# A change to a kernel

A Trainium2 kernel in raw Bass. Each change is traced through the code before it is run; then its result is given, and at the end why.

## The inputs

From the reference program:

~~~python
kernel_name = 'mk_recurrent_d1_jaxref_r8_8d5eb6'
~~~

The reference program's inputs, by name, type and shape:

~~~text
L0_attn_hidden_states: float32 [2, 1024, 512]
L0_attn_W_in: float32 [2048, 512]
L0_attn_conv_w: float32 [1024, 4]
L0_attn_conv_b: float32 [1024]
L0_attn_W_x: float32 [64, 1024]
L0_attn_W_dt: float32 [1024, 32]
L0_attn_b_dt: float32 [1024]
L0_attn_A_log: float32 [1024, 16]
L0_attn_D: float32 [1024]
L0_attn_W_out: float32 [512, 1024]
L0_ffn_gate_w: float32 [512, 8]
L0_ffn_expert_w: float32 [8, 512, 512]
~~~

## The kernel

This version passes the check below. Parts that the changes do not touch are left out, as marked.

~~~python
from contextlib import ExitStack
import concourse.bass as bass
from concourse import mybir
F32 = mybir.dt.float32
I32 = mybir.dt.int32
ALU = mybir.AluOpType
ACT = mybir.ActivationFunctionType
AX_X = mybir.AxisListType.X
P = 128
BATCH, SEQ, H = 2, 1024, 512
D_IN, N, K, R, E = 1024, 16, 4, 32, 8
TOK = BATCH * SEQ
TC = 512
NCH = TOK // TC
PER_ROW = SEQ // TC
NT = D_IN // P
HK = H // P
TT = TC // P
NG = 4
NQ = N // NG
CH = P // NG
NR = P // CH
UNITS = NR * NQ
SSM = R + 2 * N
ONES_ROW = 64
RMS_EPS, LN_EPS = 1e-6, 1e-5
LNEXP, SILU = "natural_log_exp_and_others", "silu_and_others"
TILES = NCH * NT
QUADS = NQ * TILES
RING = 4
LAST_NORMS = 12
VECTOR_TURNS = (7, 8, 9)
WARM = 26
REP = 16 * NR
RT = SEQ // P
SLOTS = 2 * RT + E - 1
ROWS = SLOTS * P
CONSTS = 2 * P + SLOTS + RT + P + BATCH * (E + 1)
POOL_QUADS = {n: (0, 1, 2) if 7 <= n < 14 else (0, 1, 2, 3) for n in range(TILES) if 2 <= n % (PER_ROW * NT) < 14}
POOL_QUADS.update({14: (2, 3), 15: (0, 1), 18: (0, 1, 2), 24: (0, 1, 2), 30: (0,)})
SLOT_STEPS = ({2: (0, 1), 3: (2, 3), 4: (4, 5), 5: (6, 7), 6: (8, 9), 7: (10, 11), 8: (12, None), 9: (13, 14), 10: (15, 16), 11: (17, 18), 12: (19, 20), 13: (21, 22)},
              {2: (None, 0), 3: (1, 2), 4: (3, 4), 5: (5, 6), 6: (7, 8), 7: (9, 10), 8: (11, 12), 9: (13, 14), 10: (15, 16), 11: (17, 18), 12: (19, 20), 13: (21, 22)})
CLEARS = {n: (4 * (n - 1), min(4 * n, SLOTS)) for n in range(1, 7)}
TAKES = [6, 7, 8, 9, 10, 11, 12, 13]
PUTS = {(0, 3): (0, 3), (1, 0): (3, 6), (1, 1): (6, 8)}
PUTS.update({(n + (n < 13), 0 if n < 13 else 3): (RT + i, RT + i + 1) for i, n in enumerate(TAKES)})
VECTOR_LOG = (0, 1, 2, 3, 4, 5, 7, 8, 10, 11, 12, 16, 17, 18, 19, 21, 23, 24, 26, 27, 28, 29, 31)
EARLY_X = {3: 1, 4: 3, 5: 5, 6: 7}
STEPS_AMONG_SCANS = (1, 3, 5, 10, 15, 19, 21, 26, 27, 29)
GATE_BEHIND = (3, 5, 9, 10, 15, 18, 19, 21, 25, 26, 27, 29, 30)
SILU_SOON = (24, 25, 26, 27, 28, 29, 30)
LATE_X = {2: 0, 3: 2, 4: 4, 5: 6}
def act_turns(k):
    return sum(j not in VECTOR_TURNS for j in range(k))
def vector_turns(k):
    return k - act_turns(k)
def pe_log(k):
    return 2 <= k < TILES and k not in VECTOR_LOG
def pe_logs(k):
    return sum(pe_log(j) for j in range(k))
def slots_at(c, t):
    return SLOT_STEPS[c // PER_ROW].get(NT * (c % PER_ROW) + t, (None, None))
def early_x(c, t):
    return EARLY_X.get(t) if c < NCH - 1 else None
def late_x(c, t):
    return LATE_X.get(t) if c < NCH - 1 else None
def split_out(c, t):
    if c % PER_ROW == 0:
        return None
    if c == NCH - 1:
        return t if t < TT else None
    return 2 * t if t < TT // 2 else None
def whole_out(c, t):
    return 2 * t + 1 if c % PER_ROW and c < NCH - 1 and t < TT // 2 else None
def pool_pairs(m):
    return sum(on_pool(k) for k in range(m))
def on_pool(m):
    return m % NQ in POOL_QUADS.get(m // NQ, ())
def dve_pairs(m):
    return m - pool_pairs(m)
def kept_states(m):
    c, rest = divmod(m, NQ * NT)
    kept = 2 * NQ * NT * ((c + 1) // 2)
    return kept + (2 * rest if c % PER_ROW < PER_ROW - 1 else 0)
def scan_moe(nc, x, wx_in, wg_in, wdt_in, wxp, wring, gate_w, means, a_log, conv_w, conv_b, d_skip,
             route_consts, bc_dram, xn_rows, xnT_rows, slot_x, slot_rows, s_rows, out):
    with ExitStack() as ctx:
        def sb(name, *shape, dtype=F32):
            return ctx.enter_context(nc.sbuf_tensor(name, [P, *shape], dtype))
        def ps(name, *shape):
            return ctx.enter_context(nc.psum_tensor(name, [P, *shape], F32))
        def sem(name):
            return ctx.enter_context(nc.semaphore(name))
# ... lines 94 to 96 left out
        rep = sb("rep", 2, NR, 2, TC)
# ... lines 98 to 112 left out
        dtu = sb("dtu", 2, TC)
        dt, u = dtu[:, 0, :], dtu[:, 1, :]
        dt_in = sb("dt_in", TC)
        x_slot = sb("x_slot", 2, H)
        xT_slot = sb("xT_slot", HK, P)
        y_slot = sb("y_slot", H)
        zeros = sb("zeros", H)
        state = sb("state", NT * UNITS)
        a_neg = sb("a_neg", NT * UNITS)
        cw, cb, dsk = sb("cw", NT * K), sb("cb", NT), sb("dsk", NT)
        ident = sb("ident", P)
        stack = sb("stack", CH)
        diag = sb("diag", P)
        rows = sb("rows", 2 * 16, dtype=I32)
        row1, row2 = rows[:, 0:16], rows[:, 16:32]
        p1, p2 = sb("p1", 16), sb("p2", 16)
        e_row = sb("e_row", BATCH * SLOTS, dtype=I32)
        w_gate = x_slot[:, 1, 0:HK * CH].rearrange("p (k e) -> p k e", k=HK)
        spare = [moe[:, i, :] for i in range(TT)]
        ident_i, stats, mv = spare[0][:, 0:P], spare[1][:, 0:96], spare[1][:, 96:128]
# ... lines 133 to 142 left out
        before, ones, slot_no = consts[:, 0:P], consts[:, P:2 * P], consts[:, 2 * P:2 * P + SLOTS]
# ... lines 144 to 148 left out
        over = spare[2][:, 256:384].rearrange("p (g j) -> p g j", j=RT)
        logit_T, past = x_slot[:, 0, :], x_slot[:, 0, 0:BATCH * SLOTS * (E - 1)].rearrange("p (b j e) -> p b j e", j=SLOTS, e=E - 1)
        x_in = rep[:, :, :, :, :].rearrange("p a r k t -> p (a r k) t")
        x_w = drive[:, 0:2, :, :].rearrange("p s r t -> p (s r) t")
        later_xnT = xy[:, 1, :, :].rearrange("p (c k) t -> p c k t", k=HK)
        sc = ps("sc_ps", NR, TC)
        y_ps, x_ps, dt_ps, f_ps = ps("y_ps", TC), ps("x_ps", TC), ps("dt_ps", TC), ps("f_ps", TC)
        pos, count = f_ps[:, 0:P], f_ps[:, P:P + BATCH * E]
# ... lines 157 to 162 left out
        def x_bank(j):
            return (x_ps[:, :], sc[:, 2, :], sc[:, 3, :])[j % 3] if j < NT else x_ps[:, :]
        def padded(j):
            if j >= NT or j % 3 == 0:
                return x_pad[:, :]
            return drive[:, 1 + j % 3, 0:2, :].rearrange("p r t -> p (r t)")[:, 0:TC + K - 1]
        def first_rows(c, i):
            return moe[:, i, :] if c < NCH - 1 else xy[:, 0, i, :]
        def staged(k, s):
            if k < RT:
                return w_ring[:, k // HK, k % HK, :] if s else w_out[:, k, :]
            return moe[:, 2 * (k % 2) + s, :]
        def out_bank(c, i):
            if c < NCH - 1:
                return x_ps[:, :] if i % 2 == 0 else f_ps[:, :]
            return (x_ps[:, :], dt_ps[:, :], f_ps[:, :], sc[:, 0, :])[i]
        def gate_bank(c, t):
            return x_ps if t == NT - 1 and c < NCH - 1 else dt_ps
        def ssm_bank(c):
            return dt_ps if c == 0 else x_ps
        def mean_bank(c):
            return x_ps if c == 0 else dt_ps
        def residual(c, i):
            return w_ring[:, 1, i, :] if c < NCH - 1 else xnT[:, 0, i, :]
        def turn_bank(k):
            return (sc[:, 0, :], sc[:, 1, :], y_ps[:, :], f_ps[:, :])[k % 4]
        def turned(k):
            c, j = divmod(k, TT)
            to = xnT[:, c, :, :] if c < 2 else later_xnT[:, c - 2, :, :]
            return to[:, :, P * j:P * (j + 1)], turn_bank(k).rearrange("p (k t) -> p k t", k=HK)
        def turns_done(eng, count):
            eng.wait_ge(tr_ev, act_turns(count))
            if vector_turns(count):
                eng.wait_ge(tr_dv, vector_turns(count))
        def xn_part(c, h):
            return xnT[:, c, h, :] if c < 2 else later_xnT[:, c - 2, h, :]
# ... lines 199 to 207 left out
        s_c = [sem(f"s_c{q}") for q in range(NQ)]
        s_rep = [[sem(f"s_rep{a}_{h}") for h in range(2)] for a in range(2)]
        s_wo = sem("s_wo")
        s_stage, s_xnT = sem("s_stage"), sem("s_xnT")
# ... lines 212 to 219 left out
        xn_ok = sem("xn_ok")
        tr_mm, tr_ev, tr_dv = sem("tr_mm"), sem("tr_ev"), sem("tr_dv")
        rs_ok = sem("rs_ok")
        lgT_mm, lgT_ok, lg_mm = sem("lgT_mm"), sem("lgT_ok"), sem("lg_mm")
# ... lines 224 to 226 left out
        zero_ok = sem("zero_ok")
        s_zero, s_xn = [sem(f"s_zero{b}") for b in range(BATCH)], sem("s_xn")
        s_take, s_scat = [sem(f"s_take{s}") for s in range(3)], [sem(f"s_scat{s}") for s in range(3)]
        s_gx = [sem(f"s_gx{s}") for s in range(2)]
# ... lines 231 to 244 left out
        relu_ok, w_ok, log_mm = sem("relu_ok"), sem("w_ok"), sem("log_mm")
        sp_ok, dt_ok, dt_cp = sem("sp_ok"), sem("dt_ok"), sem("dt_cp")
        decay_ok, drive_ok, scan_ok = sem("decay_ok"), sem("drive_ok"), sem("scan_ok")
        state_ok = sem("state_ok")
        first_half = sem("first_half")
# ... lines 250 to 260 left out
        def column(t, q, r):
            return t * UNITS + q * NR + r
        def low_done(eng, m):
            if on_pool(m):
                eng.wait_ge(pool_ok, pool_pairs(m + 1))
            else:
                eng.wait_ge(low_ok, dve_pairs(m + 1))
        def drives_done(eng, count):
            eng.wait_ge(drive_ok, count)
        def rows_put(eng, b):
            if b == 0:
                eng.wait_ge(s_scat[2], 16 * 2 * RT)
                return
            for s in range(2):
                eng.wait_ge(s_scat[s], 16 * RT)
        def rep_landed(eng, k):
            for h in range(2):
                eng.wait_ge(s_rep[k % 2][h], REP // 2 * (k // 2 + 1))
        @block.sync
        def _(sp):
# ... lines 281 to 292 left out
            def load_w_g(n):
                if n:
                    sp.wait_ge(g_mm, n)
                sp.dma_start(w_g[:, :, :], wg_in[n % NT]).then_inc(s_wg, 16)
            def load_w_x(j):
                if j > NT:
                    sp.wait_ge(x_mm, j)
                sp.dma_start(w_x[:, :, :], wx_in[j % NT]).then_inc(s_wx, 16)
# ... lines 301 to 303 left out
            def clear_slots(b, lo, hi):
                sp.dma_start(slot_x[b].rearrange("(p j) h -> p j h", p=P)[:, lo:hi, :],
                             zeros[:, :].rearrange("p (o h) -> p o h", o=1).broadcast_to([P, hi - lo, H])).then_inc(s_zero[b], 16)
            sp.wait_ge(zero_ok, 1)
            clear_slots(0, 0, SLOTS)
            for k in range(16):
                sp.wait_ge(xn_ok, k + 1)
                sp.dma_start(xn_rows[P * k:P * (k + 1), :], x_in[:, k, :]).then_inc(s_xn, 16)
            def stage_xnT():
                for c in range(2, NCH):
                    turns_done(sp, TT * (c + 1))
                    sp.dma_start(xnT_rows[c - 2], later_xnT[:, c - 2, :, :]).then_inc(s_stage, 16)
            def take_first():
                sp.dma_start(w_out[:, :, :], xn_rows[0:P * RT, :].rearrange("(k p) h -> p k h", p=P)).then_inc(s_take[2], 16)
            def take_rows(k):
                if k == RT:
                    sp.wait_ge(prob_ok, 1)
                elif k >= RT + 2:
                    sp.wait_ge(s_scat[k % 2], 32 * ((k - RT) // 2))
                for s in range(2):
                    sp.dma_start(staged(k, s), xn_rows[P * k:P * (k + 1), :]).then_inc(s_take[k % 2], 16)
            def load_slot(b, j):
                if j >= SLOTS:
                    return
                m = SLOTS * b + j
                if j == 0:
                    rows_put(sp, b)
                if m >= 2:
                    sp.wait_ge(xt_mm, m - 1)
                sp.dma_start(x_slot[:, m % 2, :], slot_x[b][P * j:P * (j + 1), :]).then_inc(s_gx[m % 2], 16)
            def load_expert(b, j):
                if j >= SLOTS:
                    return
                if j >= 2:
                    sp.wait_ge(f_mm, SLOTS * b + j - 1)
                row = sp.value_load(e_row[0:1, SLOTS * b + j:SLOTS * b + j + 1], min_val=0, max_val=P * (E - 1))
                sp.dma_start(w_ring[:, j % 2, :, :], w_rows[bass.ds(row, P), :, :]).then_inc(s_wr[j % 2], 16)
            def load_xnT(c):
                sp.wait_ge(g_mm, NT * (c - 1))
                sp.wait_ge(s_stage, 16 * (NCH - 2))
                sp.dma_start(xnT[:, c % 2, :, :], xnT_rows[c - 2]).then_inc(s_xnT, 16)
            def spread(k):
                sp.wait_ge(dt_ok, k + 1)
                sp.wait_ge(dt_cp, k + 1)
                if k >= 2:
                    sp.wait_ge(decay_ok, UNITS * (k - 1))
                    drives_done(sp, NQ * (k - 1))
                for r in range(NR):
                    rows = dtu[CH * r:CH * (r + 1), :, :].rearrange("c k (o t) -> c o (k t)", o=1)
                    sp.dma_start(rep[:, k % 2, r, :, :].rearrange("p k t -> p (k t)"),
                                 rows.broadcast_to([CH, NG, 2 * TC])).then_inc(s_rep[k % 2][r // 2], 16)
            def store_rows(c):
                sp.wait_ge(dtin_ok, c + 1)
                sp.dma_start(bc_dram[c], dt_in[R:R + 2 * N, :]).then_inc(s_bc0, 16)
            def spread_rows(c, q, k, dst, done):
                rows = bc_dram[c, k:k + N, :].rearrange("(o g q) t -> q o g t", o=1, q=NQ)[q]
                sp.dma_start(dst[:, q, :], rows.broadcast_to([CH, NG, TC])).then_inc(done[q], 16)
            def spread_b(c, q):
                if q == 0:
                    sp.wait_ge(s_bc0, 16 * (c + 1))
                if c:
                    drives_done(sp, NQ * (NT * c - 1) + q + 1)
                spread_rows(c, q, 0, b_all, s_b)
            def spread_c(c, q):
                if c:
                    m = NQ * (NT * c - 1) + q
                    low_done(sp, m)
                    sp.wait_ge(high_ok, m + 1)
                spread_rows(c, q, N, c_all, s_c)
            def store(c, i):
                k = TT * c + i
                if c < NCH - 1:
                    sp.wait_ge(o_add, k + 1)
                else:
                    sp.wait_ge(last_add, i + 1)
                sp.dma_start(out_t[k], first_rows(c, i)).then_inc(s_out[i], 16)
            def load_kept(c):
                b = c // PER_ROW
                sp.wait_ge(f_mm, SLOTS * (b + 1))
                sp.wait_ge(s_keep, 16 * TT * (b + 1))
                sp.dma_start(w_ring[:, 0, :, :], s_rows[b].rearrange("(i p) h -> p i h", p=P)).then_inc(s_s, 16)
            def load_residual(c):
                rows = x[TC * c:TC * (c + 1), :].rearrange("(i p) h -> p i h", p=P)
                if c == NCH - 1:
                    sp.wait_ge(g_mm, NT * c)
                    sp.dma_start(xnT[:, 0, :, :], rows).then_inc(s_res[c], 16)
                    return
                if c % PER_ROW:
                    sp.wait_ge(o_add, TT * c)
                sp.dma_start(w_ring[:, 1, :, :], rows).then_inc(s_res[c], 16)
            store_rows(0)
            spread_b(0, 0)
            sp.wait_ge(s_xn, 16 * 16)
            sp.wait_ge(tr_mm, 16)
            spread(0)
            spread_c(0, 0)
            for q in range(1, NQ):
                spread_b(0, q)
                spread_c(0, q)
            take_first()
            stage_xnT()
            for n in range(TILES):
                c, t = divmod(n, NT)
                b, even = c // PER_ROW, c % PER_ROW == 0
                first_slot, second_slot = slots_at(c, t)
                if n == 4:
                    rows_put(sp, 0)
                    for half in range(2):
                        sp.dma_start(w_out[:, HK * half:HK * (half + 1), :], wring[E + half]).then_inc(s_wo, 16)
                chunk_end = t == NT - 1 and c < NCH - 1
                if not even and t == NT - 2:
                    load_kept(c - 1)
                    load_residual(c - 1)
                if c == NCH - 1 and t == NT - 2:
                    load_residual(c)
                if chunk_end:
                    store_rows(c + 1)
                    for q in range(NQ - 1):
                        spread_b(c + 1, q)
                    spread_c(c + 1, 0)
                if c and t == 0:
                    spread_c(c, 2)
                    spread_c(c, 3)
                if early_x(c, t) is not None and early_x(c, t) < NT - 1:
                    load_w_x(NT * (c + 1) + early_x(c, t) + 1)
                if n + 1 < TILES:
                    spread(n + 1)
                    load_w_g(n + 1)
                if even and t == 1:
                    if c:
                        sp.wait_ge(kept_mul, TT * b)
                        load_residual(c - 1)
                    load_slot(b, 0)
                    load_expert(b, 0)
                if even and t == 2:
                    if c:
                        load_w_x(NT * (c + 1) + late_x(c, t) + 1)
                        sp.wait_ge(o_add, TT * c)
                    load_slot(b, 1)
                    load_expert(b, 1)
                if c and t == 1 and c + 1 < NCH:
                    load_xnT(c + 1)
                if n in CLEARS:
                    clear_slots(1, *CLEARS[n])
                if n in TAKES:
                    take_rows(RT + TAKES.index(n))
                if first_slot is not None:
                    load_slot(b, first_slot + 2)
                    load_expert(b, first_slot + 2)
                if chunk_end:
                    spread_b(c + 1, NQ - 1)
# ... lines 455 to 473 left out
        def _(pool):
# ... lines 475 to 479 left out
            def put_rows(lo, hi):
                for k in range(lo, hi):
                    b = k // RT
                    if k == 0:
                        pool.wait_ge(slot_ok, 1)
                    if k % RT == 0:
                        pool.wait_ge(s_zero[b], 16 * len(CLEARS) if b else 16)
                    pool.wait_ge(scaled, 2 * (k + 1))
                    for s, row in enumerate((row1, row2)):
                        pool.indirect_dma_start(slot_x[b][:, :], bass.IndirectOffsetOnAxis(ap=row[:, k:k + 1], axis=0),
                                                staged(k, s), None).then_inc(s_scat[k % 2 if b else 2], 16)
# ... lines 491 to 503 left out
            def add_second(c):
                b = c // PER_ROW
                for i in range(TT):
                    pool.wait_ge(s_pair[c % 2][i], 16 * (2 * (c // 2) + 1))
                    pool.indirect_dma_start(first_rows(c, i), None, slot_rows[b][:, :],
                                            bass.IndirectOffsetOnAxis(ap=row2[:, TT * c + i:TT * c + i + 1], axis=0),
                                            compute_op=ALU.add).then_inc(s_pair[c % 2][i], 16)
            def drives(m):
# ... lines 512 to 519 left out
                if t == 0:
                    pool.wait_ge(s_b[q], 16 * (c + 1))
                pool.tensor_tensor(drive[:, m % RING, :, :], rep[:, n % 2, :, 1, :],
                                   b_all[:, q:q + 1, :].broadcast_to([P, NR, TC]), ALU.mult).then_inc(drive_ok, 1)
            def low_products(m):
                n, q = divmod(m, NQ)
                if not on_pool(m):
                    return
                c, t = divmod(n, NT)
                pool.wait_ge(scan_ok, NR * m + 2)
                if c % PER_ROW < PER_ROW - 1:
                    pool.wait_ge(state_ok, kept_states(m) + 1)
                if t == 0:
                    pool.wait_ge(s_c[q], 16 * (c + 1))
                pool.tensor_tensor(drive[:, m % RING, 0:2, :], drive[:, m % RING, 0:2, :],
                                   c_all[:, q:q + 1, :].broadcast_to([P, 2, TC]), ALU.mult).then_inc(pool_ok, 1)
            def multiply_kept(c, lo, hi):
                b = c // PER_ROW
                pool.wait_ge(s_s, 16 * (b + 1))
                for i in range(lo, hi):
                    pool.wait_ge(moe_ok, TT * c + i + 1)
                    pool.tensor_tensor(moe[:, i, :], w_ring[:, 0, i, :], moe[:, i, :], ALU.mult).then_inc(kept_mul, 1)
            def add_residual(c, i):
                b = c // PER_ROW
                if c % PER_ROW:
                    pool.wait_ge(o_mul, TT * b + i + 1)
                else:
                    pool.wait_ge(kept_mul, TT * b + i + 1)
                pool.wait_ge(s_res[c], 16)
                pool.tensor_tensor(moe[:, i, :], moe[:, i, :], residual(c, i), ALU.add).then_inc(o_add, 1)
# ... lines 550 to 557 left out
            for h in range(2):
                pool.wait_ge(s_rep[0][h], REP // 2)
                pool.tensor_tensor(drive[:, 0, 2 * h:2 * h + 2, :], rep[:, 0, 2 * h:2 * h + 2, 1, :],
                                   b_all[:, 0:1, :].broadcast_to([P, 2, TC]), ALU.mult).then_inc(drive_ok if h else first_half, 1)
            drives(1)
            for n in range(TILES):
# ... lines 564 to 608 left out
        def _(act):
# ... lines 610 to 613 left out
            def link(ins):
                links[0] += 1
                ins.then_inc(act_link, 1)
                act.wait_ge(act_link, links[0])
            def copy_transposed(tiles):
                for k in tiles:
                    act.wait_ge(tr_mm, k + 1)
                    act.copy(*turned(k)).then_inc(tr_ev, 1)
            def copy_x(j):
                c, t = divmod(j, NT)
                kept = j - 2 if j < NT else j
                if kept > 0:
                    act.wait_ge(conv_ok, kept)
                    act.wait_ge(halo_ok, kept)
                pad = halo[:, t, :] if c % PER_ROW else no_halo[:, :]
                act.activation(padded(j)[:, 0:K - 1], pad, ACT.Copy).then_inc(pad_ok, 1)
                act.wait_ge(x_mm, j + 1)
                act.copy(padded(j)[:, K - 1:], x_bank(j)).then_inc(x_ev, 1)
                act.wait_ge(pad_ok, j + 1)
                act.wait_ge(x_ev, j + 1)
                act.activation(x_bank(j), padded(j)[:, 0:TC], ACT.Identity, scale=cw[:, t * K:t * K + 1],
                               bias=cb[:, t:t + 1]).then_inc(tap_ok, 1)
                act.activation(halo[:, t, :], padded(j)[:, TC:TC + K - 1], ACT.Copy).then_inc(halo_ok, 1)
            def silu_x(j):
                c, t = divmod(j, NT)
                act.wait_ge(conv_ok, j + 1)
                act.activation(xy[:, c % 2, t, :], xy[:, c % 2, t, :], ACT.Silu).then_inc(x_ok, 1)
# ... lines 641 to 661 left out
            def exponent(k):
                act.wait_ge(dt_mm, k + 1)
                if k:
                    act.wait_ge(dt_ok, k)
                act.activation(t_e[:, :], dt_ps[:, :], ACT.Abs).then_inc(abs_ok, 1)
                act.wait_ge(abs_ok, k + 1)
                act.activation(t_e[:, :], t_e[:, :], ACT.Exp, scale=-1.0).then_inc(exp_ok, 1)
                if pe_log(k):
                    act.activation(dt_ps[:, :], dt_ps[:, :], ACT.Relu).then_inc(relu_ok, 1)
            def logarithm(k):
                act.wait_ge(exp_ok, k + 1)
                act.activation(t_w[:, :], t_e[:, :], ACT.Identity, bias=1.0).then_inc(w_ok, 1)
                act.activation(t_l[:, :], t_e[:, :], ACT.Ln, bias=1.0).then_inc(ln_ok, 1)
                if pe_log(k):
                    act.wait_ge(w_ok, k + 1 + pe_logs(k))
                    act.activation(t_w[:, :], t_w[:, :], ACT.Identity, scale=-1.0, bias=1.0).then_inc(w_ok, 1)
            def softplus(k):
                exponent(k)
                logarithm(k)
            def keep_dt(k):
                act.wait_ge(dt_ok, k + 1)
                if k:
                    rep_landed(act, k - 1)
                act.copy(dt, dt_ps[:, :]).then_inc(dt_cp, 1)
            def keep_states(m, h):
                n, q = divmod(m, NQ)
                c, t = divmod(n, NT)
                if c % PER_ROW == PER_ROW - 1:
                    return
                lo = column(t, q, 2 * h)
                if h == 0 and on_pool(m):
                    last = drive[:, m % RING, 0:2, TC - 1]
                else:
                    last = sc[:, 2 * h:2 * h + 2, TC - 1]
                act.activation(state[:, lo:lo + 2], last, ACT.Copy).then_inc(state_ok, 1)
            def decays(m, h):
                n, q = divmod(m, NQ)
                if n >= TILES:
                    return
                t = n % NT
                if m:
                    if h:
                        act.wait_ge(high_ok, m)
                    elif on_pool(m - 1):
                        act.wait_ge(scan_ok, NR * (m - 1) + 2)
                    else:
                        act.wait_ge(low_ok, dve_pairs(m))
                    keep_states(m - 1, h)
                    if (m - 1) // (NQ * NT) % PER_ROW < PER_ROW - 1:
                        act.wait_ge(state_ok, kept_states(m - 1) + h + 1)
                if q == 0:
                    act.wait_ge(s_rep[n % 2][h], REP // 2 * (n // 2 + 1))
                for r in (2 * h, 2 * h + 1):
                    lo = column(t, q, r)
                    act.activation(sc[:, r, :], rep[:, n % 2, r, 0, :], ACT.Exp,
                                   scale=a_neg[:, lo:lo + 1]).then_inc(decay_ok, 1)
            def copy_slot_T(b, j):
                if j is None:
                    return
                m = SLOTS * b + j
                act.wait_ge(xt_mm, m + 1)
                if m:
                    act.wait_ge(f_mm, m)
                act.copy(xT_slot[:, :, :], f_ps[:, :].rearrange("p (k t) -> p k t", k=HK)).then_inc(xt_ev, 1)
            def copy_slot_y(b, j):
                if j is None:
                    return
                m = SLOTS * b + j
                act.wait_ge(f_mm, m + 1)
                if m:
                    act.wait_ge(s_ys, 16 * m)
                act.copy(y_slot[:, :], f_ps[:, :]).then_inc(f_ev, 1)
            def store_slot(b, j):
                if j is None:
                    return
                m = SLOTS * b + j
                act.wait_ge(f_ev, m + 1)
                act.dma_start(slot_rows[b][P * j:P * (j + 1), :], y_slot[:, :]).then_inc(s_ys, 16)
            def copy_out(c, i):
                act.wait_ge(o_mm, TT * c + i + 1)
                k = TT * (c // PER_ROW) + i
                if k:
                    act.wait_ge(s_keep, 16 * k)
                else:
                    act.wait_ge(s_zero[0], 16)
                    act.wait_ge(s_zero[1], 16 * len(CLEARS))
                act.copy(zeros[:, :], x_ps[:, :]).then_inc(s_ev, 1)
            def store_out(c, i):
                b = c // PER_ROW
                act.wait_ge(s_ev, TT * b + i + 1)
                act.dma_start(s_rows[b][P * i:P * (i + 1), :], zeros[:, :]).then_inc(s_keep, 16)
            def diagonal(n):
                if n:
                    act.wait_ge(skip_mm, n)
                act.activation(diag[:, :], ident[:, :], ACT.Copy, scale=dsk[:, n % NT:n % NT + 1]).then_inc(diag_ok, 1)
            def silu_gate(n):
                c, t = divmod(n, NT)
                act.wait_ge(g_mm, n + 1)
                if n:
                    act.wait_ge(gated, n)
                act.activation(gate[:, :], gate_bank(c, t)[:, :], ACT.Silu).then_inc(g_ok, 1)
            def scale_rows(lo, hi):
                for k in range(lo, hi):
                    if k == 0:
                        act.wait_ge(prob_ok, 1)
                    if k < RT:
                        act.wait_ge(s_take[2], 16)
                    else:
                        act.wait_ge(s_take[k % 2], 32 * ((k - RT) // 2 + 1))
                    for s, prob in ((1, p2), (0, p1)):
                        act.activation(staged(k, s), staged(k, 0 if k < RT else s), ACT.Copy,
                                       scale=prob[:, k:k + 1]).then_inc(scaled, 1)
            def silu_moe(c, lo, hi):
                for i in range(lo, hi):
                    act.wait_ge(s_pair[c % 2][i], 32 * (c // 2 + 1))
                rows = moe[:, lo:hi, :] if c < NCH - 1 else xy[:, 0, lo:hi, :]
                act.activation(rows, rows, ACT.Silu).then_inc(moe_ok, hi - lo)
            def rms(c):
                act.wait_ge(ssm_mm, c + 1)
                if c:
                    act.wait_ge(dt_ok, NT * c)
                act.activation(t_e[0:SSM, :], ssm_bank(c)[0:SSM, :], ACT.Square).then_inc(sq_ok, 1)
            def rms_root(c):
                act.wait_ge(mean_mm, c + 1)
                link(act.activation(t_w[0:SSM, :], mean_bank(c)[0:SSM, :], ACT.Ln, bias=eps[0:SSM, 0:1]))
                act.activation(t_w[0:SSM, :], t_w[0:SSM, :], ACT.Exp, scale=-0.5).then_inc(ssm_r, 1)
            rms(0)
            act.preload_act_table_set(LNEXP)
            rms_root(0)
            copy_transposed(range(10, 16))
            softplus(0)
            act.wait_ge(lgT_mm, 1)
            act.copy(logit_T[:, :], f_ps[:, :]).then_inc(lgT_ok, 1)
            keep_dt(0)
            softplus(1)
            act.wait_ge(a_ok, 1)
            decays(0, 0)
            decays(0, 1)
            act.wait_ge(lg_d, 1)
            act.activation(weight, weight, ACT.Exp).then_inc(lg_e, 1)
            for n in range(TILES):
                c, t = divmod(n, NT)
                m = NQ * n
                b, even = c // PER_ROW, c % PER_ROW == 0
                first_slot, second_slot = slots_at(c, t)
                left_slot = slots_at((n - 1) // NT, (n - 1) % NT)[1] if n else None
                early, late, left = early_x(c, t), late_x(c, t), late_x(c, t - 1)
                chunk_end = t == NT - 1 and c < NCH - 1
                rms_tile = t == NT - 2 and c < NCH - 1
                if n:
                    decays(m, 1)
                if chunk_end:
                    softplus(n + 1)
                elif t < NT - 1:
                    keep_dt(n + 1)
                copy_slot_y(b, left_slot)
                diagonal(n)
                store_slot(b, left_slot)
                decays(m + 1, 0)
                if t and whole_out(c, t - 1) is not None:
                    copy_out(c - 1, whole_out(c, t - 1))
                    store_out(c - 1, whole_out(c, t - 1))
                if chunk_end:
                    keep_dt(n + 1)
                if early is not None:
                    copy_x(NT * (c + 1) + early)
                decays(m + 1, 1)
                copy_slot_T(b, first_slot)
                if n in SILU_SOON:
                    act.preload_act_table_set(SILU)
                    silu_gate(n)
                    act.preload_act_table_set(LNEXP)
                decays(m + 2, 0)
                if n not in SILU_SOON:
                    act.preload_act_table_set(SILU)
                    if left is not None:
                        silu_x(NT * (c + 1) + left)
                    if early is not None:
                        silu_x(NT * (c + 1) + early)
                    silu_gate(n)
                    if (c and even and t == 1) or (not even and t == NT - 1):
                        silu_moe(c - 1, 0, TT)
                    act.preload_act_table_set(LNEXP)
                decays(m + 2, 1)
                copy_slot_y(b, first_slot)
                store_slot(b, first_slot)
                if n == 0:
                    scale_rows(0, 2)
                decays(m + 3, 0)
# ... lines 851 to 874 left out
        def _(dve):
            links = [0]
            def link(ins):
                links[0] += 1
                ins.then_inc(dve_link, 1)
                dve.wait_ge(dve_link, links[0])
            def newton(v, r, t):
                link(dve.tensor_tensor(t, v, r, ALU.mult))
                link(dve.tensor_tensor(t, t, r, ALU.mult))
                link(dve.tensor_scalar(t, t, -0.5, 1.5, ALU.mult, ALU.add))
                link(dve.tensor_tensor(r, r, t, ALU.mult))
# ... lines 886 to 889 left out
            def spreads(g):
                if g:
                    dve.wait_ge(s_x[g], 16 * TT)
                for k in range(g * TT, (g + 1) * TT):
                    if g == 0:
                        dve.wait_ge(s_x0[k], 16)
                    dve.bn_stats(stats[:, k, :], x_in[:, k, :]).then_inc(dve_link, 1)
                    links[0] += 1
            def variances(lo, hi):
                dve.wait_ge(dve_link, links[0])
                for k in range(lo, hi):
                    dve.bn_aggr(mv[:, k, :], stats[:, k, :]).then_inc(dve_link, 1)
                    links[0] += 1
                dve.wait_ge(dve_link, links[0])
                dve.tensor_scalar(nv[:, lo:hi], mv[:, lo:hi, 1], LN_EPS, None, ALU.add).then_inc(ln_v, 1)
            def normalise(tiles):
                for k in tiles:
                    dve.tensor_scalar(x_in[:, k, :], x_in[:, k, :], mv[:, k, 0:1], nr[:, k:k + 1],
                                      ALU.subtract, ALU.mult).then_inc(xn_ok, 1)
            def roots(count, lo, hi):
                dve.wait_ge(ln_r, count)
                newton(nv[:, lo:hi], nr[:, lo:hi], nt_[:, lo:hi])
# ... lines 912 to 915 left out
            dve.wait_ge(id_ok, 1)
            link(dve.tensor_reduce(stack[:, :], ident[:, :].rearrange("p (c g) -> p c g", g=NG), AX_X, ALU.add))
            dve.sem_inc(stack_ok, 1)
            per_chunk, per_row, by_expert = "p (c j) e -> p c j e", "p (b j) e -> p b j e", "p (b e j) -> p b j e"
            def route_ranks():
                dve.wait_ge(lg_mm, 1)
                link(dve.tensor_copy(logit[:, :, :].rearrange(per_chunk, j=TT),
                                     y_ps[:, :].rearrange("p (j c f) -> p c j f", c=NCH, f=CH)[:, :, :, 0:E]))
                dve.tensor_reduce(m1, logit[:, :, :], AX_X, ALU.max).then_inc(dve_link, 1)
                dve.tensor_tensor(beats, logit[:, :, :].rearrange("p t (o e) -> p t o e", o=1).broadcast_to([P, 16, E, E]),
                                  logit[:, :, :].rearrange("p t (f o) -> p t f o", o=1).broadcast_to([P, 16, E, E]),
                                  ALU.is_ge).then_inc(dve_link, 1)
                links[0] += 2
                dve.wait_ge(dve_link, links[0])
                for f in range(E - 1):
                    dve.tensor_tensor(beats[:, :, f, f + 1:], logit[:, :, f + 1:],
                                      logit[:, :, f:f + 1].broadcast_to([P, 16, E - 1 - f]), ALU.is_gt).then_inc(dve_link, 1)
                    links[0] += 1
                dve.wait_ge(dve_link, links[0])
# ... lines 935 to 941 left out
                dve.tensor_tensor(weight.rearrange(by_expert, e=E, j=RT), logit[:, :, :].rearrange(per_row, j=RT),
                                  m1.rearrange("p (b j o) -> p b j o", b=BATCH, o=1).broadcast_to([P, BATCH, RT, E]),
                                  ALU.subtract).then_inc(lg_d, 1)
                link(dve.tensor_tensor(second, both, first, ALU.subtract))
            def route_rows():
                dve.wait_ge(pos_mm, 1)
                link(dve.memset(tiles[:, :, 0:1], 0.0))
                link(dve.tensor_tensor(over, count.rearrange("p (g o) -> p g o", o=1).broadcast_to([P, BATCH * E, RT]),
                                       steps.rearrange("p (o j) -> p o j", o=1).broadcast_to([P, BATCH * E, RT]), ALU.is_gt))
                link(dve.tensor_reduce(tiles[:, :, 1:], over.rearrange("p (b e) j -> p b e j", e=E), AX_X, ALU.add))
                for to in (tile0, tile1):
# ... lines 953 to 956 left out
                for b in range(BATCH):
                    part = pos.rearrange("p (b e j) -> p b e j", e=E, j=RT)[:, b, :, :]
                    link(dve.tensor_tensor(row_of.rearrange("p (b e j) -> p b e j", e=E, j=RT)[:, b, :, :], part,
                                           tile0[:, b, 0:E].rearrange("p (e o) -> p e o", o=1).broadcast_to([P, E, RT]), ALU.add))
                    dve.tensor_tensor(past[:, b, :, :], tile1[:, b:b + 1, 1:E].broadcast_to([P, SLOTS, E - 1]),
                                      slot_no.rearrange("p (j o) -> p j o", o=1).broadcast_to([P, SLOTS, E - 1]),
                                      ALU.is_le).then_inc(dve_link, 1)
                    links[0] += 1
                dve.wait_ge(dve_link, links[0])
                link(dve.tensor_tensor(sel, picks, row_of.rearrange("p (o s) -> p o s", o=1).broadcast_to([P, 2, P]), ALU.mult))
                dve.tensor_reduce(row_ps.rearrange("p (g j) -> p g j", j=RT), sel.rearrange("p k (b e j) -> p (k b) j e", b=BATCH, j=RT), AX_X, ALU.add).then_inc(dve_link, 1)
                dve.tensor_reduce(e_no, past.rearrange("p b j e -> p (b j) e"), AX_X, ALU.add).then_inc(dve_link, 1)
                links[0] += 2
                dve.wait_ge(dve_link, links[0])
                dve.tensor_scalar(rows[:, :], row_ps, float(P), None, ALU.mult).then_inc(dve_link, 1)
                dve.tensor_scalar(e_row[:, :], e_no, float(P), None, ALU.mult).then_inc(dve_link, 1)
                links[0] += 2
                dve.wait_ge(dve_link, links[0])
                dve.sem_inc(slot_ok, 1)
            def route_weights():
                dve.wait_ge(lg_e, 1)
                link(dve.tensor_tensor(sel, picks, weight.rearrange("p (o s) -> p o s", o=1).broadcast_to([P, 2, P]), ALU.mult))
                link(dve.tensor_reduce(e_both.rearrange("p k (b j) -> p (k b) j", j=RT), sel.rearrange("p k (b e j) -> p (k b) j e", b=BATCH, j=RT),
                                       AX_X, ALU.add))
                link(dve.tensor_reduce(r1, e_both.rearrange("p k t -> p t k"), AX_X, ALU.add))
                link(dve.reciprocal(r1, r1))
                link(dve.tensor_tensor(p1[:, :], e1, r1, ALU.mult))
                dve.tensor_tensor(p2[:, :], e2, r1, ALU.mult).then_inc(prob_ok, 1)
# ... lines 985 to 998 left out
            def convolve(j):
                for k in range(1, K):
                    tap(j, k)
# ... lines 1002 to 1016 left out
            for k in VECTOR_TURNS:
                dve.wait_ge(tr_mm, k + 1)
                dve.tensor_copy(*turned(k)).then_inc(tr_dv, 1)
            def times_x(k):
                c, t = divmod(k, NT)
                if pe_log(k):
                    dve.wait_ge(log_mm, pe_logs(k + 1))
                else:
                    dve.wait_ge(sp_ok, k + 1 - pe_logs(k))
                dve.wait_ge(x_ok, k + 1)
                if k:
                    rep_landed(dve, k - 1)
                dve.tensor_tensor(u, dt_ps[:, :], xy[:, c % 2, t, :], ALU.mult).then_inc(dt_ok, 1)
            def larger_part(k):
                dve.wait_ge(ln_ok, k + 1)
                dve.scalar_tensor_tensor(out=dt_ps[:, :], in0=dt_ps[:, :], scalar=0.0, in1=t_e[:, :],
                                         op0=ALU.max, op1=ALU.add).then_inc(part_ok, 1)
            def less_rounding(k):
                dve.wait_ge(part_ok, 2 * (k - pe_logs(k)) + 1)
                dve.scalar_tensor_tensor(out=dt_ps[:, :], in0=t_w[:, :], scalar=-1.0, in1=dt_ps[:, :],
                                         op0=ALU.add, op1=ALU.subtract).then_inc(part_ok, 1)
            def plus_log(k):
                dve.wait_ge(part_ok, 2 * (k - pe_logs(k)) + 2)
                dve.tensor_tensor(dt_ps[:, :], t_l[:, :], dt_ps[:, :], ALU.subtract).then_inc(sp_ok, 1)
            def step_sizes(k):
                larger_part(k)
                less_rounding(k)
                plus_log(k)
                times_x(k)
            def scan(m, r):
# ... lines 1047 to 1050 left out
                elif m == 0 or r == 0:
                    drives_done(dve, m + 1)
                follows = c % PER_ROW > 0
                if follows:
                    dve.wait_ge(state_ok, kept_states(m - NQ * NT) + r // 2 + 1)
                lo = column(t, q, r)
                to = drive[:, m % RING, r, :] if r < 2 and on_pool(m) else sc[:, r, :]
                dve.wait_ge(decay_ok, NR * m + r + 1)
                dve.tensor_tensor_scan(to, sc[:, r, :], drive[:, m % RING, r, :],
                                       state[:, lo:lo + 1] if follows else 0.0,
                                       ALU.mult, ALU.add).then_inc(scan_ok, 1)
            def products(m, h):
                n, q = divmod(m, NQ)
                c, t = divmod(n, NT)
                dve.wait_ge(scan_ok, NR * m + 2 * h + 2)
                if t == 0:
                    dve.wait_ge(s_c[q], 16 * (c + 1))
                dve.tensor_tensor(drive[:, m % RING, 2 * h:2 * h + 2, :], sc[:, 2 * h:2 * h + 2, :],
                                  c_all[:, q:q + 1, :].broadcast_to([P, 2, TC]),
                                  ALU.mult).then_inc(high_ok if h else low_ok, 1)
            def low_product(m):
                if not on_pool(m):
                    products(m, 0)
            def gate_tile(n):
                c, t = divmod(n, NT)
                dve.wait_ge(sum_ok, NQ * (n + 1))
                dve.wait_ge(g_ok, n + 1)
                dve.tensor_tensor(xy[:, c % 2, t, :], y_ps[:, :], gate[:, :], ALU.mult).then_inc(gated, 1)
            def out_tile(c, i):
                k = TT * c + i
                dve.wait_ge(o_mm, k + 1)
                dve.wait_ge(moe_ok, k + 1)
                dve.tensor_tensor(first_rows(c, i), out_bank(c, i), first_rows(c, i), ALU.mult).then_inc(o_mul, 1)
            def add_residual_last(i):
                c = NCH - 1
                dve.wait_ge(o_mul, TT * (c // PER_ROW) + i + 1)
                dve.wait_ge(s_res[c], 16)
                dve.tensor_tensor(first_rows(c, i), first_rows(c, i), residual(c, i), ALU.add).then_inc(last_add, 1)
            def rms(c):
                dve.wait_ge(ssm_r, c + 1)
                r, mean, tmp = t_w[0:SSM, :], mean_bank(c)[0:SSM, :], t_l[0:SSM, :]
                link(dve.scalar_tensor_tensor(out=mean, in0=mean, scalar=RMS_EPS, in1=r, op0=ALU.add, op1=ALU.mult))
                link(dve.tensor_tensor(mean, mean, r, ALU.mult))
                link(dve.scalar_tensor_tensor(out=tmp, in0=mean, scalar=-3.0, in1=r, op0=ALU.add, op1=ALU.mult))
                if c:
                    dve.wait_ge(s_bc0, 16 * c)
                    dve.wait_ge(dt_mm, NT * c)
                dve.scalar_tensor_tensor(out=dt_in[0:SSM, :], in0=tmp, scalar=-0.5, in1=ssm_bank(c)[0:SSM, :],
                                         op0=ALU.mult, op1=ALU.mult).then_inc(dtin_ok, 1)
# ... lines 1100 to 1203 left out
        def _(pe):
            pe.wait_ge(id_ok, 1)
            def transposes(tiles):
                for k in tiles:
                    pe.wait_ge(xn_ok, k + 1)
                    if k >= 4:
                        turns_done(pe, k - 3)
                    for h in range(HK):
                        last = pe.transpose(turn_bank(k)[:, P * h:P * (h + 1)], x_in[:, k, P * h:P * (h + 1)],
                                            ident[:, :])
                    last.then_inc(tr_mm, 1)
            def router_logits():
                for h in range(HK):
                    for c in range(NCH):
                        last = pe.matmul(f_ps[CH * c:CH * (c + 1), :], w_gate[:, h, :],
                                         xn_part(c, h), start=(h == 0), stop=(h == HK - 1))
                last.then_inc(lgT_mm, 1)
            def turn_logits():
                pe.wait_ge(lgT_ok, 1)
                for j in range(TT):
                    last = pe.transpose(y_ps[:, P * j:P * (j + 1)], logit_T[:, P * j:P * (j + 1)], ident[:, :])
                last.then_inc(lg_mm, 1)
            def count_pairs():
                pe.wait_ge(pick_ok, 1)
                pe.matmul(pos, before, both, start=True, stop=False)
                pe.matmul(pos, ones, so_far, start=False, stop=True)
                pe.matmul(count, ones, so_far.rearrange("p (g j) -> p g j", j=RT)[:, :, RT - 1],
                          start=True, stop=True).then_inc(pos_mm, 1)
            def project_x(j, w):
                c, t = divmod(j, NT)
                for h in range(HK):
                    last = pe.matmul(x_bank(j), w(h), xnT[:, c % 2, h, :],
                                     start=(h == 0), stop=(h == HK - 1))
                last.then_inc(x_mm, 1)
# ... lines 1238 to 1252 left out
            def add_ssm(c, t):
                pe.wait_ge(x_ok, NT * c + t + 1)
                mm = pe.matmul(ssm_bank(c)[0:SSM, :], w_ssm[:, t, :], xy[:, c % 2, t, :], start=(t == 0), stop=(t == NT - 1))
                if t == NT - 1:
                    mm.then_inc(ssm_mm, 1)
            def means_of(c):
                pe.wait_ge(sq_ok, c + 1)
                pe.wait_ge(x_ok, NT * (c + 1))
                pe.matmul(mean_bank(c)[0:SSM, :], mean_w[0:SSM, :], t_e[0:SSM, :], start=True, stop=True).then_inc(mean_mm, 1)
            def step_sizes(k):
                c, t = divmod(k, NT)
                if t == 0:
                    pe.wait_ge(dtin_ok, c + 1)
                if k:
                    pe.wait_ge(dt_ok, k)
                    pe.wait_ge(dt_cp, k)
                if k >= 2:
                    pe.wait_ge(g_ok, k - 1)
                pe.wait_ge(s_wdt, 16)
                pe.matmul(dt_ps[:, :], w_dt[:, t, :], dt_in[:, :], start=True, stop=True).then_inc(dt_mm, 1)
            def add_log(k):
                if not pe_log(k):
                    return
                pe.wait_ge(ln_ok, k + 1)
                pe.wait_ge(w_ok, k + 1 + pe_logs(k + 1))
                pe.wait_ge(relu_ok, pe_logs(k + 1))
                pe.matmul(dt_ps[:, :], ident[:, :], t_e[:, :], start=False, stop=False, skip_group_check=True)
                pe.matmul(dt_ps[:, :], ident[:, :], t_w[:, :], start=False, stop=False, skip_group_check=True)
                pe.matmul(dt_ps[:, :], ident[:, :], t_l[:, :], start=False, stop=True, skip_group_check=True).then_inc(log_mm, 1)
            def gate_in(n):
# ... lines 1283 to 1288 left out
                else:
                    pe.wait_ge(dt_ok, min(n + 2, TILES))
                    pe.wait_ge(dt_cp, min(n + 2, TILES))
                for h in range(HK):
                    mm = pe.matmul(gate_bank(c, t)[:, :], w_g[:, h, :], xnT[:, c % 2, h, :],
                                   start=(h == 0), stop=(h == HK - 1))
                mm.then_inc(g_mm, 1)
            def turn_slot(b, j):
                if j is None:
                    return
                m = SLOTS * b + j
                pe.wait_ge(s_gx[m % 2], 16 * (m // 2 + 1))
                if m:
                    pe.wait_ge(f_ev, m)
                if b and j == 0:
                    pe.wait_ge(o_mul, TT * b)
                for h in range(HK):
                    last = pe.transpose(f_ps[:, P * h:P * (h + 1)], x_slot[:, m % 2, P * h:P * (h + 1)], ident[:, :])
                last.then_inc(xt_mm, 1)
            def expert(b, j):
                if j is None:
                    return
                m = SLOTS * b + j
                loads = ((SLOTS + 1) // 2 if j % 2 == 0 else SLOTS // 2) * b + j // 2 + 1
                pe.wait_ge(s_wr[j % 2], 16 * loads)
                pe.wait_ge(xt_ev, m + 1)
                for h in range(HK):
                    last = pe.matmul(f_ps[:, :], xT_slot[:, h, :], w_ring[:, j % 2, h, :],
                                     start=(h == 0), stop=(h == HK - 1))
                last.then_inc(f_mm, 1)
            def skip(n):
                c, t = divmod(n, NT)
                pe.wait_ge(diag_ok, n + 1)
                if n:
                    pe.wait_ge(gated, n)
                pe.matmul(y_ps[:, :], diag[:, :], xy[:, c % 2, t, :], start=True, stop=False).then_inc(skip_mm, 1)
            def sums(m):
                low_done(pe, m)
                pe.wait_ge(high_ok, m + 1)
                for r in range(NR):
                    last = pe.matmul(y_ps[CH * r:CH * (r + 1), :], stack[:, :], drive[:, m % RING, r, :],
                                     start=False, stop=(m % NQ == NQ - 1))
                last.then_inc(sum_ok, 1)
# ... lines 1332 to 1461 left out
def kernel(**inputs):
# ... lines 1463 to 1503 left out
    aps = [nc.dram_tensor(k, a.shape, I32 if a.dtype == np.int32 else F32, kind="ExternalInput").ap()
           for k, a in arrays.items()]
    bc = nc.dram_tensor("bc_rows", (NCH, 2 * N, TC), F32, kind="Internal").ap()
    xn_rows = nc.dram_tensor("xn_rows", (TOK, H), F32, kind="Internal").ap()
    xnT_rows = nc.dram_tensor("xnT_rows", (NCH - 2, P, HK, TC), F32, kind="Internal").ap()
    slot_x = [nc.dram_tensor(f"slot_x{b}", (ROWS, H), F32, kind="Internal").ap() for b in range(BATCH)]
    slot_rows = [nc.dram_tensor(f"slot_rows{b}", (ROWS, H), F32, kind="Internal").ap() for b in range(BATCH)]
    s_rows = [nc.dram_tensor(f"s_rows{b}", (TC, H), F32, kind="Internal").ap() for b in range(BATCH)]
    out = nc.dram_tensor("out", (TOK, H), F32, kind="ExternalOutput").ap()
# ... lines 1513 to 1516 left out
~~~

## The check

Each version is built for the chip and then run in the instruction-level simulator with its race detector on. The run must end, and the outputs must be finite and agree with the reference within bounds. A version can fail by a data race, a semaphore race, a deadlock, NaN or inf, wrong values, a read of memory that it has not written, or a refusal by the build. The simulator fills memory that was never written with NaN and refuses most reads of bytes that still belong to an earlier tile.

## Change 1, to the kernel above

~~~diff
--- before.py
+++ after.py
@@ -342,16 +342,6 @@
                 sp.wait_ge(g_mm, NT * (c - 1))
                 sp.wait_ge(s_stage, 16 * (NCH - 2))
                 sp.dma_start(xnT[:, c % 2, :, :], xnT_rows[c - 2]).then_inc(s_xnT, 16)
-            def spread(k):
-                sp.wait_ge(dt_ok, k + 1)
-                sp.wait_ge(dt_cp, k + 1)
-                if k >= 2:
-                    sp.wait_ge(decay_ok, UNITS * (k - 1))
-                    drives_done(sp, NQ * (k - 1))
-                for r in range(NR):
-                    rows = dtu[CH * r:CH * (r + 1), :, :].rearrange("c k (o t) -> c o (k t)", o=1)
-                    sp.dma_start(rep[:, k % 2, r, :, :].rearrange("p k t -> p (k t)"),
-                                 rows.broadcast_to([CH, NG, 2 * TC])).then_inc(s_rep[k % 2][r // 2], 16)
             def store_rows(c):
                 sp.wait_ge(dtin_ok, c + 1)
                 sp.dma_start(bc_dram[c], dt_in[R:R + 2 * N, :]).then_inc(s_bc0, 16)
@@ -395,7 +385,6 @@
             spread_b(0, 0)
             sp.wait_ge(s_xn, 16 * 16)
             sp.wait_ge(tr_mm, 16)
-            spread(0)
             spread_c(0, 0)
             for q in range(1, NQ):
                 spread_b(0, q)
@@ -427,7 +416,6 @@
                 if early_x(c, t) is not None and early_x(c, t) < NT - 1:
                     load_w_x(NT * (c + 1) + early_x(c, t) + 1)
                 if n + 1 < TILES:
-                    spread(n + 1)
                     load_w_g(n + 1)
                 if even and t == 1:
                     if c:
@@ -750,6 +738,16 @@
                 b = c // PER_ROW
                 act.wait_ge(s_ev, TT * b + i + 1)
                 act.dma_start(s_rows[b][P * i:P * (i + 1), :], zeros[:, :]).then_inc(s_keep, 16)
+            def spread(k):
+                act.wait_ge(dt_ok, k + 1)
+                act.wait_ge(dt_cp, k + 1)
+                if k >= 2:
+                    act.wait_ge(decay_ok, UNITS * (k - 1))
+                    drives_done(act, NQ * (k - 1))
+                for r in range(NR):
+                    rows = dtu[CH * r:CH * (r + 1), :, :].rearrange("c k (o t) -> c o (k t)", o=1)
+                    act.dma_start(rep[:, k % 2, r, :, :].rearrange("p k t -> p (k t)"),
+                                 rows.broadcast_to([CH, NG, 2 * TC])).then_inc(s_rep[k % 2][r // 2], 16)
             def diagonal(n):
                 if n:
                     act.wait_ge(skip_mm, n)
@@ -793,6 +791,9 @@
             act.wait_ge(lgT_mm, 1)
             act.copy(logit_T[:, :], f_ps[:, :]).then_inc(lgT_ok, 1)
             keep_dt(0)
+            act.wait_ge(s_xn, 16 * 16)
+            act.wait_ge(tr_mm, 16)
+            spread(0)
             softplus(1)
             act.wait_ge(a_ok, 1)
             decays(0, 0)
@@ -816,6 +817,8 @@
                     keep_dt(n + 1)
                 copy_slot_y(b, left_slot)
                 diagonal(n)
+                if t < NT - 1:
+                    spread(n + 1)
                 store_slot(b, left_slot)
                 decays(m + 1, 0)
                 if t and whole_out(c, t - 1) is not None:
@@ -823,6 +826,7 @@
                     store_out(c - 1, whole_out(c, t - 1))
                 if chunk_end:
                     keep_dt(n + 1)
+                    spread(n + 1)
                 if early is not None:
                     copy_x(NT * (c + 1) + early)
                 decays(m + 1, 1)
~~~

### Trace

1. The hunks in order.
- Hunk 1 removes `spread` from the sync block. It reads `dtu`, writes `rep[:, k % 2]`, waits on `dt_ok`, `dt_cp`, `decay_ok` and `drive_ok`, and increments `s_rep[k % 2][r // 2]`.
- Hunk 2 removes `spread(0)` from the sync prologue. The waits `s_xn` 256 and `tr_mm` 16 stay there.
- Hunk 3 removes `spread(n + 1)` from the sync loop.
- Hunk 4 defines the same `spread` in the act block, waiting on act.
- Hunk 5 adds act waits on `s_xn` 256 and `tr_mm` 16, then `spread(0)` after `keep_dt(0)`.
- Hunk 6 adds `spread(n + 1)` after `diagonal(n)` when `t < NT - 1`.
- Hunk 7 adds `spread(n + 1)` after `keep_dt(n + 1)` at a chunk end.

2. Names and operands. `drives_done(eng, count)` sits in the enclosing scope beside `rep_landed`, so act can call it. `dtu`, `rep` and `s_rep` are outer names as well. Act already issues `act.dma_start` in `store_slot` and `store_out`. The Trainium skill lists ACT as an HWDGE issuer for plain copies. The access patterns are unchanged: SBUF to SBUF, dim 0 as partition on the destination. Nothing here is refused on the printed lines.

3. Coverage of calls. n = 0..30 must issue spreads 1..31. For n = 0, t = 0 gives `spread(1)`. n = 7 is a chunk end with c = 0 and gives `spread(8)` in hunk 7. n = 23 gives `spread(24)`. n = 30 has t = 6 and gives `spread(31)`. n = 31 has t = 7 and c = 3, and neither branch fires. Each k is issued exactly once.

4. Does act wait on itself? `spread(n + 1)` waits `dt_ok` n+2 and `dt_cp` n+2. For t < 7, `keep_dt(n + 1)` stands earlier in the same iteration; it waits `dt_ok` n+2 and increments `dt_cp` to n+2. At a chunk end `keep_dt(n + 1)` is the line directly above. For `spread(0)`, `keep_dt(0)` precedes it. The `dt_cp` wait is still needed, since the Trainium skill says a same-engine order is no data fence, and it is kept. No self-wait arises.

5. The wait `decay_ok` UNITS*n at k = n+1. For n = 1 the value is 16, all decays of tile 0. Act issues `decays(m, 1)` with m = 4 at the head of n = 1, which comes after every decay of m = 0..3. For n = 30 the value is 480, tiles 0..29, all issued. The wait is met by instructions already in front.

6. The wait `drive_ok` 4n. Could pool need something that act gives only later? At the head of n, `decays(4n, 1)` waits `high_ok` 4n. That count needs `products(4n-1, 1)`, which waits for the scans of 4n-1. `scan` at r = 0 calls `drives_done(dve, m + 1)` = 4n, apart from a branch in lines left out, which lead into the printed `elif`. So by the printed flow `drive_ok` has reached 4n before act passes the loop head, and the new wait adds no cycle.

7. The prologue waits. `tr_mm` 16 was already awaited by `copy_transposed(range(10, 16))`. `s_xn` 256 needs SP to issue 16 row stores, each after `xn_ok`; SP's preceding wait is `zero_ok`. None of these printed waits requires `softplus(1)` or later act work. Does anything before `s_rep` need act beyond this point? `decays(0, 0)` waits `s_rep[0][0]` 32, and `spread(0)` is now ahead of it on the same queue. No deadlock.

8. Overwriting `rep`. `rep[:, 0]` and `rep[:, 1]` hold `x_in` at first. Among its readers are the row stores (`s_xn` 256), the transposes (`tr_mm` 16) and the normalisation behind `xn_ok`; the act waits cover all three, and `spread(1)` follows them on the same sequencer. For k >= 2 the readers of tile k-2 are act's decays (`decay_ok` 16(k-1)) and pool's drives (`drive_ok` 4(k-1)). At k = 2 these are 16 and 4, at k = 31 they are 480 and 120. Both are present in the moved body.

9. Overwriting `dtu`. `times_x(k)` and `keep_dt(k)` both call `rep_landed` for k-1, which waits the full 32*(k'//2+1) on each half. The writers therefore still wait for the reading DMAs, whoever issues them. Act cannot stall there, because `spread(k - 1)` was issued in an earlier position.

10. Semaphore counts. Each `s_rep[a][h]` gets two DMAs of 16 per k, so 32 = REP // 2. Can k+2's increments fill the count for k? `spread(k + 2)` comes after `decay_ok`, whose decays waited for k's landing, and after `dt_ok` k+3, past DVE's `rep_landed(k)`. All increments now come from act alone. Every wait is tied to one set.

11. The other side: what SP loses. The removed waits gave SP a delay of `dt_ok` n+2, `decay_ok` 16n and `drive_ok` 4n. The later SP transfers need a line each.
- `load_w_g(n)` waits `g_mm` n, and `load_w_x(j)` waits `x_mm` j.
- `load_slot` waits `xt_mm` m-1 from m = 2, and `load_expert` waits `f_mm`. The first ones follow `rows_put(sp, 0)`, which follows `slot_ok` through the scatters; `past` and `logit_T` in `x_slot[:, 0]` are read before that.
- `load_expert(1, 0)` has no `f_mm` wait, but `kept_mul` 4 stands before it, and `o_add` 8 before `load_expert(1, 1)`.
- `spread_b` and `spread_c` carry their own `drives_done`, `low_done` and `high_ok` waits from c = 1.

12. More SP transfers. `take_rows(8)` writes `moe` rows 0 and 1, which alias `spare`. It waits `prob_ok`, and SP passed `rows_put(sp, 0)` at n = 1, so `over` in `spare[2]` is dead too. `take_rows(10)` waits `s_scat[0]`. `load_xnT(2)` waits `g_mm` 8 and `s_stage` 32; `load_xnT(3)` waits `g_mm` 16. `clear_slots(1, ...)` reads `zeros`, which `copy_out` rewrites only after `s_zero[1]` 96.

13. Early SP transfers. `spread_c(0, 0)` and `take_first` no longer follow `dt_ok` 1. Might `c_all` or `w_out` still hold live scratch? `store_rows(0)` still waits `dtin_ok` 1, which follows all eight projections and convolutions of chunk 0. `s_xn` and `tr_mm` close the row data. The aliases in lines 133 to 148 are partly left out; no printed name puts scratch in `w_out` or `c_all`. Nothing printed conflicts. `stage_xnT` only reads, after `turns_done`.

14. Weighing. The riskiest new access is act's write into `rep[:, k % 2]`, closed for k >= 2 by `decay_ok` UNITS*(k-1) together with `drives_done(act, NQ * (k - 1))`, and for `spread(0)` and `spread(1)` by the act waits `s_xn` 256 and `tr_mm` 16. The next risk, act blocking on pool, closes through `high_ok`. The loosened SP order is covered by each transfer's own waits, with some doubt left in the hidden aliases. The forecast is a pass.

Verdict before the run: it passes the check (chance of passing: 88 in 100).

### Result

The version passed the check. It also gave the right result on a Trainium2 chip.

## Why change 1 passed

A near version failed with a data race:

~~~text
RaceCondition: Single-core race (core 0)
WRITE(rep) without proper synchronization with prior op READ(rep) that updates s_xn to 16, but this WRITE only waited on s_xn >= 0. Both are SDMA packets (numbered per (queue, engine) ring, over the whole run, in the order their producers registered them): prior is packets on HWDGE queue of SP (qSPDynamicHW) engines 0,1,2,3,4,5,6,7,8,9,10,11,12,13,14,15 (#27 on engine 0); current is packets on HWDGE queue of Activation (qActDynamicHW) engines 0,1,2,3,4,5,6,7,8,9,10,11,12,13,14,15 (#2 on engine 0): different DMA queues, and nothing but a waited semaphore orders packets across queues. Remedy: wa [cut]
[cut]
~~~

From that version to this one:

~~~diff
--- before.py
+++ after.py
@@ -792,4 +792,6 @@
             act.copy(logit_T[:, :], f_ps[:, :]).then_inc(lgT_ok, 1)
             keep_dt(0)
+            act.wait_ge(s_xn, 16 * 16)
+            act.wait_ge(tr_mm, 16)
             spread(0)
             softplus(1)
~~~

The riskiest place is `spread(0)`. `x_in` is a view of `rep`, whose row blocks 0 to 7 are `rep[:, 0]`. Those blocks are still read by SP's stores `sp.dma_start(xn_rows[P * k:P * (k + 1), :], x_in[:, k, :]).then_inc(s_xn, 16)`. While `spread` sat on SP, SP's own `sp.wait_ge(s_xn, 16 * 16)` stood before it. Once moved, that wait no longer orders the write, and the printed `dt_ok` and `dt_cp` waits come from the dt computation, not from those stores.

The added `act.wait_ge(s_xn, 16 * 16)` restores the order: 16 stores of 16 make 256. The near version differs by this wait and the `tr_mm` wait. Its run names the pair: READ(rep) on the SP queue updating `s_xn` to 16, WRITE(rep) on the Activation queue having "only waited on s_xn >= 0". The message states the rule, that only a waited semaphore orders packets across queues; the Trainium skill's DMA page says the same of dependent DMAs.

The message, as far as it is printed, does not name `tr_mm`. `copy_transposed(range(10, 16))` already makes act wait for `tr_mm` 16, so that added line looks redundant; a version without only it was not run.

Later overwrites keep their `decay_ok` and `drive_ok` waits in the moved body.

The trace in hindsight. Step 8 decided it: it names the row stores as readers of `rep` and closes them with `s_xn` 256. Its counts 16 and 4 at k = 2, 480 and 120 at k = 31, recompute correctly.

Step 13 is false in "`stage_xnT` only reads": it also writes `xnT_rows` in DRAM, and `load_xnT` reads that only after `s_stage` 32.

Step 6 leaned on `scan`'s left-out first branch, and step 13 left hidden aliases open. The pass settles both only for the simulator; the separate chip result was also right.

To carry over. When a DMA moves to another issuing queue, list the waits that its old queue passed before it, and check that the new queue's waits cover each one guarding the bytes it overwrites, here aliased bytes still being stored by the old queue.
